# Semaphore wait thresholds in the decoder layer: start offsets of o_ev and sum_done, and waits on f_split and st_ps in the front loop and the main loop

A Trainium2 kernel in raw Bass, reviewed for correctness before it was run.

## The reference

~~~python
import numpy as np
import jax
import jax.numpy as jnp
def _softmax(x, axis=-1):
    return jax.nn.softmax(x, axis=axis)
def _gelu(x):
    return jax.nn.gelu(x, approximate=True)
def _silu(x):
    return jax.nn.silu(x)
def _sigmoid(x):
    return jax.nn.sigmoid(x)
def _layernorm(x, axis=-1, eps=1e-05):
    m = jnp.mean(x, axis=axis, keepdims=True)
    v = jnp.var(x, axis=axis, keepdims=True)
    return (x - m) / jnp.sqrt(v + eps)
def _scatter_add(tgt, idx, src, axis=0):
    return tgt.at[idx].add(src)
def _segment_sum(src, seg, n):
    return jax.ops.segment_sum(src, seg, n)
kernel_name = 'mk_decoder_preln_d1_seqx_r4_8493af'
def setup_inputs(seed: int=0):
    np.random.seed(seed)
    _w = jnp.asarray
    def _rec_inputs():
        import jax
        import jax.numpy as jnp
        _rk = jax.random.key(seed)
        x = 4.136e-05 + 0.9999 * jax.random.normal(jax.random.fold_in(_rk, 1), (4, 512, 512), jnp.float32)
        _lenS = 512 - jax.random.randint(jax.random.fold_in(_rk, 7), (4,), 0, max(1, 512 // 4) + 1, jnp.int32)
        _lenS2 = 512 - jax.random.randint(jax.random.fold_in(_rk, 8), (4,), 0, max(1, 512 // 4) + 1, jnp.int32)
        _ctx_1024P = jax.random.normal(jax.random.fold_in(_rk, 11), (4, 16, 256), jnp.float32)
        _ctx_1024c = jax.random.dirichlet(jax.random.fold_in(_rk, 511), 0.3 * jnp.ones((16,), jnp.float32), (4, 512))
        _ctx_1024t = jnp.einsum('bsk,bkd->bsd', _ctx_1024c, _ctx_1024P)
        _ctx_1024t = _ctx_1024t * jax.lax.rsqrt(jnp.mean(jnp.square(_ctx_1024t)) + 1e-12) * 0.953939
        ctx_1024 = -0.000292821 + 1.00034 * (_ctx_1024t + 0.3 * jax.random.normal(jax.random.fold_in(_rk, 611), (4, 512, 256), jnp.float32))
        return (x, ctx_1024)
    x, ctx_1024 = _rec_inputs()
    def _L0_attn_setup():
        import jax, jax.numpy as jnp
        import numpy as np
        EMBED_DIM = 512
        HEADS = 16
        HEAD_DIM = EMBED_DIM // HEADS
        NEG_INF = -1e+30
        def _bitlinear(x, w):
            sw = 1.0 / jnp.clip(jnp.mean(jnp.abs(w)), 1e-05, None)
            wq = jnp.clip(jnp.round(w * sw), -1.0, 1.0) / sw
            w_eff = w + jax.lax.stop_gradient(wq - w)
            sx = 127.0 / jnp.clip(jnp.max(jnp.abs(x), axis=-1, keepdims=True), 1e-05, None)
            xq = jnp.clip(jnp.round(x * sx), -128.0, 127.0) / sx
            x_eff = x + jax.lax.stop_gradient(xq - x)
            return jnp.einsum('bse,oe->bso', x_eff, w_eff)
        key = jax.random.key(seed)
        ks = jax.random.split(key, 5)
        B, S, E = (2, 512, EMBED_DIM)
        std = 1.0 / np.sqrt(E)
        return {'x': jax.random.normal(ks[0], (B, S, E), dtype=jnp.float32), 'w_q': jax.random.normal(ks[1], (E, E), dtype=jnp.float32) * std, 'w_k': jax.random.normal(ks[2], (E, E), dtype=jnp.float32) * std, 'w_v': jax.random.normal(ks[3], (E, E), dtype=jnp.float32) * std, 'w_o': jax.random.normal(ks[4], (E, E), dtype=jnp.float32) * std}
    _L0_attn_all = _L0_attn_setup()
    _L0_attn_in = {k: v for k, v in _L0_attn_all.items() if k in ('w_q', 'w_k', 'w_v', 'w_o')}
    del _L0_attn_all
    def _L0_xattn_setup():
        import jax, jax.numpy as jnp
        import numpy as np
        import math
        B, L, DM = (2, 512, 256)
        DS, DC, EXP = (16, 4, 2)
        DI = EXP * DM
        DR = math.ceil(DM / 16)
        DT_MIN, DT_MAX, DT_FLOOR = (0.001, 0.1, 0.0001)
        def _ssm_forward(hidden_states, z, in_proj_w, conv_w, conv_b, x_proj_w, dt_proj_w, dt_proj_b, A_log, D):
            b = hidden_states.shape[0]
            x = jnp.einsum('ed,bld->bel', in_proj_w, hidden_states)
            xp = jnp.pad(x, ((0, 0), (0, 0), (DC - 1, 0)))
            xc = jax.lax.conv_general_dilated(xp, conv_w[:, None, :], window_strides=(1,), padding='VALID', dimension_numbers=('NCH', 'OIH', 'NCH'), feature_group_count=DI)
            u = jax.nn.silu(xc + conv_b[None, :, None])
            x_dbl = jnp.einsum('ke,bel->bkl', x_proj_w, u)
            dt_lo = x_dbl[:, :DR]
            Bm = x_dbl[:, DR:DR + DS]
            Cm = x_dbl[:, DR + DS:]
            delta = jax.nn.softplus(jnp.einsum('er,brl->bel', dt_proj_w, dt_lo) + dt_proj_b[None, :, None])
            A = -jnp.exp(A_log)
            def step(state, xs):
                d_t, B_t, C_t, u_t = xs
                dA = jnp.exp(d_t[..., None] * A)
                state = state * dA + (d_t * u_t)[..., None] * B_t[:, None, :]
                y_t = jnp.einsum('ben,bn->be', state, C_t)
                return (state, y_t)
            xs = (jnp.moveaxis(delta, -1, 0), jnp.moveaxis(Bm, -1, 0), jnp.moveaxis(Cm, -1, 0), jnp.moveaxis(u, -1, 0))
            state0 = jnp.zeros((b, DI, DS), delta.dtype)
            _, ys = jax.lax.scan(step, state0, xs)
            y = jnp.moveaxis(ys, 0, -1)
            y = y + D[None, :, None] * u
            y = y * jax.nn.silu(z)
            return jnp.swapaxes(y, 1, 2)
        key = jax.random.key(seed)
        ks = jax.random.split(key, 8)
        hidden_states = jax.random.normal(ks[0], (B, L, DM), jnp.float32)
        z = jax.random.normal(ks[1], (B, DI, L), jnp.float32)
        in_proj_w = jax.random.normal(ks[2], (DI, DM), jnp.float32) * DM ** (-0.5)
        conv_w = jax.random.normal(ks[3], (DI, DC), jnp.float32) * DC ** (-0.5)
        conv_b = jnp.zeros((DI,), jnp.float32)
        x_proj_w = jax.random.normal(ks[4], (DR + 2 * DS, DI), jnp.float32) * DI ** (-0.5)
        dt_std = DR ** (-0.5)
        dt_proj_w = jax.random.uniform(ks[5], (DI, DR), jnp.float32, -dt_std, dt_std)
        dt = jnp.exp(jax.random.uniform(ks[6], (DI,), jnp.float32) * (math.log(DT_MAX) - math.log(DT_MIN)) + math.log(DT_MIN))
        dt = jnp.clip(dt, DT_FLOOR)
        dt_proj_b = dt + jnp.log(-jnp.expm1(-dt))
        A_log = jnp.log(jnp.broadcast_to(jnp.arange(1, DS + 1, dtype=jnp.float32), (DI, DS)))
        D = jnp.ones((DI,), jnp.float32)
        return dict(hidden_states=hidden_states, z=z, in_proj_w=in_proj_w, conv_w=conv_w, conv_b=conv_b, x_proj_w=x_proj_w, dt_proj_w=dt_proj_w, dt_proj_b=dt_proj_b, A_log=A_log, D=D)
    _L0_xattn_all = _L0_xattn_setup()
    _L0_xattn_in = {k: v for k, v in _L0_xattn_all.items() if k in ('in_proj_w', 'conv_w', 'conv_b', 'x_proj_w', 'dt_proj_w', 'dt_proj_b', 'A_log', 'D')}
    del _L0_xattn_all
    def _L0_ffn_setup():
        import jax, jax.numpy as jnp
        import numpy as np
        HIDDEN = 512
        INTER = 352
        N_EXPERTS = 8
        TOP_K = 2
        BSZ, SEQ = (1, 512)
        key = jax.random.key(seed)
        k1, k2, k3, k4, k5 = jax.random.split(key, 5)
        scale_h = 1.0 / np.sqrt(HIDDEN)
        scale_i = 1.0 / np.sqrt(INTER)
        return {'hidden_states': jax.random.normal(k1, (BSZ, SEQ, HIDDEN), dtype=jnp.float32), 'router_w': jax.random.uniform(k2, (N_EXPERTS, HIDDEN), jnp.float32, -scale_h, scale_h), 'w_gate': jax.random.uniform(k3, (N_EXPERTS, INTER, HIDDEN), jnp.float32, -scale_h, scale_h), 'w_up': jax.random.uniform(k4, (N_EXPERTS, INTER, HIDDEN), jnp.float32, -scale_h, scale_h), 'w_down': jax.random.uniform(k5, (N_EXPERTS, HIDDEN, INTER), jnp.float32, -scale_i, scale_i)}
    _L0_ffn_all = _L0_ffn_setup()
    _L0_ffn_in = {k: v for k, v in _L0_ffn_all.items() if k in ('router_w', 'w_gate', 'w_up', 'w_down')}
    del _L0_ffn_all
    return {'x': x, 'ctx_1024': ctx_1024, 'L0_attn_w_q': _L0_attn_in['w_q'], 'L0_attn_w_k': _L0_attn_in['w_k'], 'L0_attn_w_v': _L0_attn_in['w_v'], 'L0_attn_w_o': _L0_attn_in['w_o'], 'L0_xattn_in_proj_w': _L0_xattn_in['in_proj_w'], 'L0_xattn_conv_w': _L0_xattn_in['conv_w'], 'L0_xattn_conv_b': _L0_xattn_in['conv_b'], 'L0_xattn_x_proj_w': _L0_xattn_in['x_proj_w'], 'L0_xattn_dt_proj_w': _L0_xattn_in['dt_proj_w'], 'L0_xattn_dt_proj_b': _L0_xattn_in['dt_proj_b'], 'L0_xattn_A_log': _L0_xattn_in['A_log'], 'L0_xattn_D': _L0_xattn_in['D'], 'L0_ffn_router_w': _L0_ffn_in['router_w'], 'L0_ffn_w_gate': _L0_ffn_in['w_gate'], 'L0_ffn_w_up': _L0_ffn_in['w_up'], 'L0_ffn_w_down': _L0_ffn_in['w_down']}
def reference(x, ctx_1024, L0_attn_w_q, L0_attn_w_k, L0_attn_w_v, L0_attn_w_o, L0_xattn_in_proj_w, L0_xattn_conv_w, L0_xattn_conv_b, L0_xattn_x_proj_w, L0_xattn_dt_proj_w, L0_xattn_dt_proj_b, L0_xattn_A_log, L0_xattn_D, L0_ffn_router_w, L0_ffn_w_gate, L0_ffn_w_up, L0_ffn_w_down):
    import jax
    import jax.numpy as jnp
    def _L0_attn_ref(x, w_q, w_k, w_v, w_o):
        import jax, jax.numpy as jnp
        import numpy as np
        EMBED_DIM = 512
        HEADS = 16
        HEAD_DIM = EMBED_DIM // HEADS
        NEG_INF = -1e+30
        def _bitlinear(x, w):
            sw = 1.0 / jnp.clip(jnp.mean(jnp.abs(w)), 1e-05, None)
            wq = jnp.clip(jnp.round(w * sw), -1.0, 1.0) / sw
            w_eff = w + jax.lax.stop_gradient(wq - w)
            sx = 127.0 / jnp.clip(jnp.max(jnp.abs(x), axis=-1, keepdims=True), 1e-05, None)
            xq = jnp.clip(jnp.round(x * sx), -128.0, 127.0) / sx
            x_eff = x + jax.lax.stop_gradient(xq - x)
            return jnp.einsum('bse,oe->bso', x_eff, w_eff)
        B, S, E = x.shape
        H, D = (HEADS, HEAD_DIM)
        q = _bitlinear(x, w_q).reshape(B, S, H, D).transpose(0, 2, 1, 3)
        k = _bitlinear(x, w_k).reshape(B, S, H, D).transpose(0, 2, 1, 3)
        v = _bitlinear(x, w_v).reshape(B, S, H, D).transpose(0, 2, 1, 3)
        attn = jnp.einsum('bhsd,bhtd->bhst', q, k) / np.sqrt(D).astype(np.float32)
        causal = jnp.tril(jnp.ones((S, S), dtype=bool))
        attn = jnp.where(causal[None, None], attn, NEG_INF)
        attn = jax.nn.softmax(attn, axis=-1)
        out = jnp.einsum('bhst,bhtd->bhsd', attn, v)
        out = out.transpose(0, 2, 1, 3).reshape(B, S, E)
        return _bitlinear(out, w_o)
    def _L0_xattn_ref(hidden_states, z, in_proj_w, conv_w, conv_b, x_proj_w, dt_proj_w, dt_proj_b, A_log, D):
        import jax, jax.numpy as jnp
        import numpy as np
        import math
        B, L, DM = (2, 512, 256)
        DS, DC, EXP = (16, 4, 2)
        DI = EXP * DM
        DR = math.ceil(DM / 16)
        DT_MIN, DT_MAX, DT_FLOOR = (0.001, 0.1, 0.0001)
        def _ssm_forward(hidden_states, z, in_proj_w, conv_w, conv_b, x_proj_w, dt_proj_w, dt_proj_b, A_log, D):
            b = hidden_states.shape[0]
            x = jnp.einsum('ed,bld->bel', in_proj_w, hidden_states)
            xp = jnp.pad(x, ((0, 0), (0, 0), (DC - 1, 0)))
            xc = jax.lax.conv_general_dilated(xp, conv_w[:, None, :], window_strides=(1,), padding='VALID', dimension_numbers=('NCH', 'OIH', 'NCH'), feature_group_count=DI)
            u = jax.nn.silu(xc + conv_b[None, :, None])
            x_dbl = jnp.einsum('ke,bel->bkl', x_proj_w, u)
            dt_lo = x_dbl[:, :DR]
            Bm = x_dbl[:, DR:DR + DS]
            Cm = x_dbl[:, DR + DS:]
            delta = jax.nn.softplus(jnp.einsum('er,brl->bel', dt_proj_w, dt_lo) + dt_proj_b[None, :, None])
            A = -jnp.exp(A_log)
            def step(state, xs):
                d_t, B_t, C_t, u_t = xs
                dA = jnp.exp(d_t[..., None] * A)
                state = state * dA + (d_t * u_t)[..., None] * B_t[:, None, :]
                y_t = jnp.einsum('ben,bn->be', state, C_t)
                return (state, y_t)
            xs = (jnp.moveaxis(delta, -1, 0), jnp.moveaxis(Bm, -1, 0), jnp.moveaxis(Cm, -1, 0), jnp.moveaxis(u, -1, 0))
            state0 = jnp.zeros((b, DI, DS), delta.dtype)
            _, ys = jax.lax.scan(step, state0, xs)
            y = jnp.moveaxis(ys, 0, -1)
            y = y + D[None, :, None] * u
            y = y * jax.nn.silu(z)
            return jnp.swapaxes(y, 1, 2)
        return _ssm_forward(hidden_states, z, in_proj_w, conv_w, conv_b, x_proj_w, dt_proj_w, dt_proj_b, A_log, D)
    def _L0_ffn_ref(hidden_states, router_w, w_gate, w_up, w_down):
        import jax, jax.numpy as jnp
        import numpy as np
        HIDDEN = 512
        INTER = 352
        N_EXPERTS = 8
        TOP_K = 2
        BSZ, SEQ = (1, 512)
        B, S, H = hidden_states.shape
        x = hidden_states.reshape(-1, H)
        T = x.shape[0]
        logits = jnp.einsum('th,eh->te', x.astype(jnp.float32), router_w.astype(jnp.float32))
        probs = jax.nn.softmax(logits, axis=-1)
        scores, topk_idx = jax.lax.top_k(probs, TOP_K)
        topk_w = scores / (jnp.sum(scores, axis=-1, keepdims=True) + 1e-20)
        g = jnp.einsum('th,eih->tei', x, w_gate)
        u = jnp.einsum('th,eih->tei', x, w_up)
        act = jax.nn.silu(g) * u
        y = jnp.einsum('tei,ehi->teh', act, w_down)
        comb = jnp.zeros((T, N_EXPERTS), x.dtype).at[jnp.arange(T)[:, None], topk_idx].set(topk_w.astype(x.dtype))
        out = jnp.einsum('te,teh->th', comb, y)
        return out.reshape(B, S, H)
    x = x + _L0_attn_ref(_layernorm(x, axis=-1), L0_attn_w_q, L0_attn_w_k, L0_attn_w_v, L0_attn_w_o)
    x = x + _L0_xattn_ref(ctx_1024, _layernorm(x, axis=-1), L0_xattn_in_proj_w, L0_xattn_conv_w, L0_xattn_conv_b, L0_xattn_x_proj_w, L0_xattn_dt_proj_w, L0_xattn_dt_proj_b, L0_xattn_A_log, L0_xattn_D)
    x = x + _L0_ffn_ref(_layernorm(x, axis=-1), L0_ffn_router_w, L0_ffn_w_gate, L0_ffn_w_up, L0_ffn_w_down)
    return x
_drawn_inputs = setup_inputs
def setup_inputs(seed=0):
    import zlib
    import numpy as np
    out = dict(_drawn_inputs(seed))
    spreads = {'L0_xattn_conv_b': (0.0, 0.1), 'L0_xattn_D': (1.0, 0.2)}
    factors = {'L0_xattn_dt_proj_w': 4.765}
    for name, (base, spread) in spreads.items():
        noise = np.random.default_rng([zlib.crc32(name.encode()), seed]).standard_normal(out[name].shape)
        drawn = base * np.exp(spread * noise) if base else spread * noise
        out[name] = jnp.asarray(drawn.astype(out[name].dtype))
    for name, factor in factors.items():
        out[name] = (out[name] * factor).astype(out[name].dtype)
    return out
~~~

## The kernel before

This version passed the check below.

Parts that the change does not touch are left out, as marked.

~~~python
from contextlib import ExitStack
import concourse.bass as bass
from concourse import mybir
P = 128
NB, S, E = 4, 512, 512
KT = E // P
TOK = NB * S
TT = TOK // P
TB = S // P
HD, HG = 32, 4
NG = 4
NST = 16
DCX = 256
KC = DCX // P
DC = 4
DR = 16
NBC = 2 * NST
XR = 3 * NBC + DR
TURNS = NB * NG
NE, FI = 8, 352
FK = 3
FL = FI - 2 * P
TILES = (2 * TOK) // P + NE - 1
LAST = TILES - 1
EPS = 1e-5
ROUND = 1.5 * 2.0**23
KB = 1024
W_UP = 16.0
CHUNKS = 2 * NE
FRONT_DVE, JOIN_DVE = 27, 29
ALU = mybir.AluOpType
ACT = mybir.ActivationFunctionType
AX = mybir.AxisListType.X
# ... lines 34 to 38 left out
MAX_STEP = [[m for m in range(16) if 1 + m // 3 == n] for n in range(NST)]
AT_STEP = [[i for i in range(16) if 8 + i // 2 == n] for n in range(NST)]
QZ_STEP = {3: [0], 4: [1], 10: [2], 12: [3]}
HEAD_STEP = [11, 13, 15, NST]
SUM_FIRST, SUM_LAST = 9, 14
NSUM = SUM_LAST - SUM_FIRST + 1
NACC = NST - NSUM
DELTA_STEP = [7, 9, 10, 12, 13]
MT_STEP = 7
NDA, NBS, NH, NHC, NPT = 4, 4, 3, 4, 3
class Chain:
# ... lines 50 to 63 left out
    def link(self, ins):
        self.eng.wait_ge(self.sem, self.mark(ins))
def apart(eng, steps):
    eng.sem_inc(steps, 1)
def decoder_layer(nc, x, ctx_t, w_attn_t, in_w_t, ssm_par, xp_t, dt_w_t, router_t, wg_t, wu_t, wd_t,
                  k_square, k_sel, k_shift, k_head, k_route, out):
    x_tok = x.rearrange("b (t p) c -> b p t c", p=P)
    with ExitStack() as ctx:
# ... lines 72 to 74 left out
        def psum(name, shape, dt):
            return ctx.enter_context(nc.psum_tensor(name, shape, dt))
        def sem(name):
            return ctx.enter_context(nc.semaphore(name))
# ... lines 79 to 220 left out
        slots_x = nc.dram_tensor("slots_x", (TILES * P, E), F32, kind="Internal").ap()
        slots_y = nc.dram_tensor("slots_y", (TILES * P, E), F32, kind="Internal").ap()
# ... lines 223 to 240 left out
        q_ps, q_ev, k_ps, k_ev, v_ps, v_ev, s_ps, max_done, mhl_done, mT_ps, mT_ev = map(
            sem, ("q_ps", "q_ev", "k_ps", "k_ev", "v_ps", "v_ev", "s_ps", "max_done", "mhl_done",
                  "mT_ps", "mT_ev"))
        sum_done = sem("sum_done")
        q16_done, k16_done, qz_done = sem("q16_done"), sem("k16_done"), sem("qz_done")
        st_ps, exp_done, pv_done, o_ev, dtw_ev = map(sem, ("st_ps", "exp_done", "pv_done", "o_ev", "dtw_ev"))
        main_done = sem("main_done")
        d_jx, j_used, j_quant, j_tr, j_trev, j_proj, j_x1, j_stats, j_rstd, j_silu, j_zt, j_gate = map(
            sem, ("d_jx", "j_used", "j_quant", "j_tr", "j_trev", "j_proj", "j_x1", "j_stats", "j_rstd",
                  "j_silu", "j_zt", "j_gate"))
        j_stats2, j_rstd2, j_nm2, j_norm, j_nt, j_ntev, j_lg, j_lgev = map(
            sem, ("j_stats2", "j_rstd2", "j_nm2", "j_norm", "j_nt", "j_ntev", "j_lg", "j_lgev"))
# ... lines 253 to 267 left out
        def _(sp):
# ... lines 269 to 299 left out
            for b in range(NB):
                sp.wait_ge(j_used, b + 1)
                sp.dma_start(j_x[:], x_tok[b]).then_inc(d_jx, 16)
                w, w_t, done = ((wg, wg_t, d_wg), (wu, wu_t, d_wu))[b // 2]
# ... lines 304 to 326 left out
        def _(pool):
            own = Chain(pool, pool_own)
            nc.gpsimd.memset(zeros[:], 0.0).then_inc(zeroed, 1)
            nc.gpsimd.memset(onesF[:], 1.0).then_inc(consts, 1)
            nc.gpsimd.memset(onesB[:], 1.0).then_inc(consts, 1)
            own.link(nc.gpsimd.memset(halfs[:], -0.5))
            pool.sem_inc(dBu_done, NBS)
            def deviation(b):
                pool.wait_ge(f_stats, b + 1)
                nc.gpsimd.tensor_tensor(rstd[:], vare[:], halfs[:], ALU.pow).then_inc(f_rstd, 1)
            deviation(0)
            with pool.Fori(0, NB - 1) as i:
                deviation(i + 1)
                cols = bass.ts(i, S)
                pool.wait_ge(bc_1, i + 1)
                pool.wait_ge(f_split, i)
                apart(pool, pool_steps)
                nc.gpsimd.tensor_tensor(f_r1[0:3 * NBC], xd[0:3 * NBC, cols], bcs[:, cols], ALU.subtract).then_inc(rest_1, 1)
                pool.wait_ge(bc_2, i + 1)
                apart(pool, pool_steps)
                nc.gpsimd.tensor_tensor(f_r1[2 * NBC:3 * NBC], f_r1[2 * NBC:3 * NBC], bcs[2 * NBC:, cols],
                                        ALU.subtract).then_inc(rest_2, 1)
                pool.wait_ge(rest_2, i + 1)
            def softplus_end(nx, par_, i, part):
                if part == 0:
                    pool.wait_ge(dt_u1, i)
                    own.link(nc.gpsimd.tensor_tensor(sp_ab[:], sp_u1[:], sp_one[:, 0:1].broadcast_to([P, S]), ALU.subtract))
                elif part == 1:
                    own.link(nc.gpsimd.tensor_tensor(sp_ex[:], sp_ex[:], sp_ab[:], ALU.subtract))
                elif part == 2:
                    pool.wait_ge(dt_relu, i)
# ... lines 358 to 366 left out
            for part in range(5):
                softplus_end(0, 0, 1, part)
            with pool.Fori(0, TURNS // 2) as pair:
              own.turn(pair, 8)
              for c in range(2):
                it = pair * 2 + c
                pool.wait_ge(du_done, it + 1)
                for n in range(NST):
                    pool.wait_ge(B_ev, it * NST + n + 2)
                    pool.wait_ge(scan_done, it * NST + n + 1)
                    nc.gpsimd.tensor_tensor(dBu[:, n % NDA], du[:, c], Bs[:, n % NBS],
                                            ALU.mult).then_inc(dBu_done, 1)
                    if n in DELTA_STEP:
                        softplus_end((it + 1) % TURNS, 1 - c, it + 2, DELTA_STEP.index(n))
            own.ended(TURNS // 2)
            pool.wait_ge(du_done, TURNS + 1)
            pool.sem_inc(main_done, 1)
            def rstd_1(b):
# ... lines 385 to 412 left out
        def _(act):
            own = Chain(act, act_own)
            for free, count in ((B_ev, 1), (exp_done, 1), (y_ev, 1), (f_trev, 2), (f_rowev, 1), (f_inev, 2),
                                (f_xdev, 1), (f_silu, 2), (j_trev, 2), (j_ntev, 2), (d_ey[0], 16),
                                (d_ey[1], 16)):
                act.sem_inc(free, count)
            def magnitudes(w):
                act.wait_ge(d_w[w], 16)
# ... lines 421 to 431 left out
            def bc_first(b):
                act.wait_ge(f_xdev, b + 2)
                apart(act, act_steps)
                nc.scalar.activation(bcs[:, bass.ts(b, S)], xd[0:3 * NBC, bass.ts(b, S)], ACT.Copy).then_inc(bc_1, 1)
            def bc_second(b):
                act.wait_ge(rest_1, b + 1)
                apart(act, act_steps)
                for rows in (slice(NBC, 2 * NBC), slice(2 * NBC, 3 * NBC)):
                    ins = nc.scalar.activation(bcs[rows, bass.ts(b, S)], f_r1[rows], ACT.Copy)
                ins.then_inc(bc_2, 1)
            def bc_third(b):
                act.wait_ge(rest_2, b + 1)
                apart(act, act_steps)
                nc.scalar.activation(bcs[2 * NBC:, bass.ts(b, S)], f_r1[2 * NBC:3 * NBC], ACT.Copy).then_inc(f_split, 1)
            def silu_u(b, g):
                act.wait_ge(f_conv, b * NG + g + 1)
                nc.scalar.activation(uy[:, b * NG + g], f_cv[:, g % 2], ACT.Silu).then_inc(f_silu, 1)
            def take_xd(b):
                act.wait_ge(f_xd, b + 1)
                nc.scalar.activation(xd[:, bass.ts(b, S)], bank[5][0:XR, :], ACT.Copy).then_inc(f_xdev, 1)
            def front(b, before):
                take_in(b, 0)
                take_in(b, 1)
# ... lines 455 to 461 left out
                take_in(b, 3)
                if before is None:
                    magnitudes(1)
                else:
                    take_xd(before)
                    bc_first(before)
                silu_u(b, 0)
                first_tap(b, 2)
                silu_u(b, 1)
                first_tap(b, 3)
                if before is None:
                    magnitudes(2)
                else:
                    bc_second(before)
                for t in range(TB):
                    act.wait_ge(f_tr, b * TB + t + 1)
                    nc.scalar.activation(xqT[:, :, bass.ds(b * S + t * P, P)],
                                         bank[t % 2].bitcast(BF16)[:, 0:E].rearrange("p (k c) -> p k c", k=KT),
                                         ACT.Copy).then_inc(f_trev, 1)
                if before is None:
                    magnitudes(3)
                else:
                    bc_third(before)
                act.wait_ge(f_row, b + 1)
                nc.scalar.activation(scale_row[:, bass.ts(b, S)], bank[2][:], ACT.Copy).then_inc(f_rowev, 1)
# ... lines 487 to 513 left out
            act.wait_ge(d_zero, 16)
            act.wait_ge(f_split, NB)
            act.wait_ge(vf_ones, 1)
            act.wait_ge(B_ps, 1)
# ... lines 518 to 521 left out
            with act.Fori(0, TURNS) as it:
                b, g = it // NG, it % NG
                for n in range(NST):
# ... lines 525 to 527 left out
                    if n == NST - 2:
                        act.wait_ge(dt_done, it + 2)
                    act.wait_ge(scan_done, it * NST + n + 3)
                    nx = it if n < NST - 2 else it + 1
                    nc.scalar.activation(dA[:, (n + 2) % NDA], delta[:, nx % 2], ACT.Exp,
                                         scale=negA[:, nx % NG, (n + 2) % NST:(n + 2) % NST + 1]).then_inc(dA_done, 1)
                    if n == 0:
# ... lines 535 to 537 left out
                        act.wait_ge(q_ev, it + 1)
                        apart(act, act_steps)
                        nc.scalar.activation(q16[:], qf[:], ACT.Copy).then_inc(q16_done, 1)
                        act.wait_ge(k_ev, it + 1)
                        apart(act, act_steps)
                        nc.scalar.activation(k16[:], kf[:], ACT.Copy).then_inc(k16_done, 1)
                        act.wait_ge(v_ps, it + 1)
                        for t in range(TB):
                            ins = nc.scalar.activation(vf[:, t, :, 0:HD],
                                                       ps_v[:, t * P:(t + 1) * P].rearrange("p (h d) -> p h d", d=HD),
                                                       ACT.Identity, scale=dqv[:, bass.ds(b * TB + t, 1)])
                        ins.then_inc(v_ev, 1)
                    if n == 1:
                        nc.scalar.activation(dt_wc[:], dt_w[:, bass.ds((it + 1) % NG * P, P)], ACT.Copy).then_inc(dtw_ev, 1)
                    for hh in QZ_STEP.get(n, []):
                        act.wait_ge(st_ps, it * 16 + max(hh - 1, 0) * TB)
                        apart(act, act_steps)
                        nc.scalar.activation(qz[hh % 2][:], qf[:], ACT.Copy, scale=headm[:, hh:hh + 1]).then_inc(qz_done, 1)
                    if n == MT_STEP:
                        act.wait_ge(mT_ps, it + 1)
                        nc.scalar.activation(mT[0:2 * HG], ps_misc.bitcast(BF16)[0:2 * HG, 0:S], ACT.Copy).then_inc(mT_ev, 1)
                    if 4 <= n < 8:
                        softplus_mid((it + 1) % NG, it + 2, (it + 1) % 2, n - 4)
                    for i in AT_STEP[n]:
                        hh, kt = i // TB, i % TB
                        w = S - kt * P
                        act.wait_ge(st_ps, it * 16 + i + 1)
                        act.wait_ge(pv_done, it * 16 + (i + 1 if i else NPT))
                        nc.scalar.activation(pT[:, i % NPT, 0:w], ps_sc[i % 2][:, 0:w], ACT.Exp).then_inc(exp_done, 1)
                act.wait_ge(y_acc, it * NACC + NACC + NHC)
                apart(act, act_steps)
                nc.scalar.activation(uy[:, it], ps_y[:], ACT.Copy).then_inc(y_ev, 1)
            act.wait_ge(y_ev, TURNS + 1)
            act.sem_inc(main_done, 1)
            def rows_back(b, t):
# ... lines 573 to 659 left out
        def _(pe):
            mm = nc.tensor.matmul
            for free, count in ((y_acc, NHC), (pv_done, NPT), (j_zt, 1), (j_nt, 2), (e_tr, 2),
                                (e_g, 2), (e_at, 2), (e_d, 2)):
                pe.sem_inc(free, count)
            pe.wait_ge(consts, 3)
            pe.wait_ge(wabs_done, 1)
# ... lines 667 to 675 left out
            def project_xd(b):
# ... lines 677 to 680 left out
                last.then_inc(f_xd, 1)
            def front(b, before):
                project_in(b, 0)
                project_in(b, 1)
                if before is not None:
                    project_xd(before)
                project_in(b, 2)
                project_in(b, 3)
# ... lines 689 to 702 left out
            with pe.Fori(0, NB - 1) as i:
                front(i + 1, i)
            pe.wait_ge(f_trev, TT + 2)
            mm(ps_misc[:], dt_w[:, 0:P], xd[:, 0:S], start=True, stop=True).then_inc(dt_ps, 1)
            project_xd(NB - 1)
            pe.wait_ge(f_xdev, NB + 1)
            pe.wait_ge(f_split, 1)
            pe.wait_ge(wt_done, 4)
            pe.wait_ge(vf_ones, 1)
            mm(ps_B[:], sel[:, 0], bcs[:, 0:S], start=True, stop=True).then_inc(B_ps, 1)
            with pe.Fori(0, TURNS) as it:
                b, g = it // NG, it % NG
                pe.wait_ge(f_split, (it + 1) % TURNS // NG + 1)
                def accumulate(n):
                    if n == SUM_LAST:
                        pe.wait_ge(sum_done, it * NSUM + NSUM)
                    else:
                        pe.wait_ge(hC_done, it * NST + n + 3)
                    if n == 0:
                        pe.wait_ge(y_ev, it + 1)
                    for t in range(TB):
                        last = mm(ps_y[:, t * P:(t + 1) * P], hC[:, n % NHC, t * P:(t + 1) * P], identF[:],
                                  start=n == 0 and t == 0, stop=n == NST - 1, is_transpose=True, skip_group_check=True)
                    last.then_inc(y_acc, 1)
                def scores(m):
                    hh, qt = m // TB, m % TB
                    if m == 0:
                        pe.wait_ge(q16_done, it + 1)
                        pe.wait_ge(k16_done, it + 1)
                    elif m == 1:
                        pe.wait_ge(v_ev, it + 1)
                    elif m == 2:
                        pe.wait_ge(o_ev, it * HG + 1)
                    else:
                        pe.wait_ge(max_done, it * 16 + m - 2)
                    w = (qt + 1) * P
                    r = slice(hh * HD, (hh + 1) * HD)
                    mm(ps_max[m % 3][:, 0:w], q16[r, qt * P:(qt + 1) * P], k16[r, 0:w],
                       start=True, stop=False, skip_group_check=True)
                    mm(ps_max[m % 3][:, w - P:w], identB[:], maskQ[:], start=False, stop=True,
                       skip_group_check=True).then_inc(s_ps, 1)
                def scores_t(i):
                    hh, kt = i // TB, i % TB
                    if i == 0:
                        pe.wait_ge(max_done, it * 16 + 16)
                        pe.wait_ge(mT_ev, it + 1)
                    if i >= 2:
                        pe.wait_ge(exp_done, it * 16 + i)
                    w = S - kt * P
                    if kt == 0:
                        pe.wait_ge(qz_done, it * HG + hh + 1)
                    mm(ps_sc[i % 2][:, 0:w], kf[:, kt * P:(kt + 1) * P], qz[hh % 2][:, kt * P:S],
                       start=True, stop=False, skip_group_check=True)
                    mm(ps_sc[i % 2][:, 0:P], identB[:], maskK[:], start=False, stop=False, skip_group_check=True)
                    mm(ps_sc[i % 2][:, 0:w], shift[:, hh], mT[:, kt * P:S], start=False, stop=True,
                       skip_group_check=True).then_inc(st_ps, 1)
                def values(i):
                    hh, kt = i // TB, i % TB
                    pe.wait_ge(exp_done, it * 16 + i + 2)
                    if kt == 0 and hh >= 2:
                        pe.wait_ge(o_ev, it * HG + hh)
                    for qt in range(kt, TB):
                        last = mm(ps_o[hh % 2][:, qt * (HD + 1):(qt + 1) * (HD + 1)], pT[:, i % NPT, (qt - kt) * P:(qt - kt + 1) * P],
                                  vf[:, kt, hh], start=kt == 0 and qt == 0, stop=kt == qt, skip_group_check=True)
                    last.then_inc(pv_done, 1)
                for n in range(NST):
                    pe.wait_ge(B_ev, it * NST + n + 2)
                    b_n = b if n < NST - 1 else (it + 1) % TURNS // NG
                    mm(ps_B[:], sel[:, (n + 1) % NST], bcs[:, bass.ds(b_n * S, S)], start=True, stop=True).then_inc(B_ps, 1)
                    pe.wait_ge(hC_done, it * NST + n + 1)
                    mm(ps_C[n % 2][:], sel[:, NST + n], bcs[:, bass.ds(b * S, S)], start=True, stop=True).then_inc(C_ps, 1)
                    if 2 <= n < SUM_FIRST + 1:
                        accumulate(n - 2)
                    if n == 4:
                        pe.wait_ge(Du_done, it + 1)
                        for t in range(TB):
                            mm(ps_y[:, t * P:(t + 1) * P], Du[:, t * P:(t + 1) * P], identF[:], start=False, stop=False,
                               is_transpose=True, skip_group_check=True)
                    if n == 0:
                        pe.wait_ge(dt_abs, it + 1)
                        pe.wait_ge(dt_relu, it + 1)
                        pe.wait_ge(o_ev, it * HG)
                        for k in range(KT):
                            last = mm(ps_misc[:], wT[:, 0, k, bass.ds(g * P, P)], xqT[:, k, bass.ds(b * S, S)],
                                      start=k == 0, stop=k == KT - 1)
                        last.then_inc(q_ps, 1)
                        pe.wait_ge(exp_done, it * 16 + 1)
                        for k in range(KT):
                            last = mm(ps_k[:], wT[:, 1, k, bass.ds(g * P, P)], xqT[:, k, bass.ds(b * S, S)],
                                      start=k == 0, stop=k == KT - 1)
                        last.then_inc(k_ps, 1)
                        for t in range(TB):
                            for k in range(KT):
                                last = mm(ps_v[:, t * P:(t + 1) * P], xqT[:, k, bass.ds(b * S + t * P, P)],
                                          wT[:, 2, k, bass.ds(g * P, P)], start=k == 0, stop=k == KT - 1)
                        last.then_inc(v_ps, 1)
                    for m in MAX_STEP[n]:
                        scores(m)
                    if n == MT_STEP:
                        pe.wait_ge(mhl_done, it + 1)
                        pe.wait_ge(dt_abs, it + 2)
                        for t in range(TB):
                            last = nc.tensor.transpose(ps_misc.bitcast(BF16)[0:2 * HG, t * P:(t + 1) * P],
                                                       mhl[:, t], identB[:])
                        last.then_inc(mT_ps, 1)
# ... lines 808 to 811 left out
                    if n == 3:
                        pe.wait_ge(q_ev, it + 1)
                        pe.wait_ge(dtw_ev, it + 1)
                        mm(ps_misc[:], dt_wc[:], xd[:, bass.ds((it + 1) % TURNS // NG * S, S)],
                           start=True, stop=True).then_inc(dt_ps, 1)
                accumulate(14)
                values(15)
                accumulate(15)
            pe.wait_ge(y_acc, TURNS * NACC + NHC)
            pe.sem_inc(main_done, 1)
            def rows_t(b):
# ... lines 823 to 829 left out
            def project(b):
                for t in range(TB):
                    pe.wait_ge(j_trev, b * TB + t + 3)
                    pe.wait_ge(j_x1, b * TB + t + 1)
                    for k in range(KT):
                        last = mm(bank[2 + t % 2][:], j_qT[:, k, t * P:(t + 1) * P], wT[:, 3, k],
                                  start=k == 0, stop=k == KT - 1)
                    last.then_inc(j_proj, 1)
            def gate_t(b, tiles):
                for t in tiles:
                    pe.wait_ge(j_silu, b * TB + t + 1)
                    pe.wait_ge(j_gate, b * TB + (t - 1 if t == 3 else 1))
                    for k in range(KT):
                        last = nc.tensor.transpose(ps_z[t % 3][:, k * P:(k + 1) * P], j_z[:, t, k * P:(k + 1) * P],
# ... lines 844 to 920 left out
                    rows_t(j + 1, c, i + 1)
                    act_t(j - 1, c)
                    gate_up(j, 1 - c, e)
                    down(j - 1, c, e_before)
            rows_t(LAST, 0, LAST // 2)
            for j in (LAST - 1, LAST):
                act_t(j - 1, (j - 1) % 2)
                gate_up(j, j % 2, expert(j))
                down(j - 1, (j - 1) % 2, expert(j - 1))
            act_t(LAST, 0)
            down(LAST, 0, expert(LAST))
        @block.vector
        def _(dve):
            own = Chain(dve, dve_own)
            v = nc.vector
            for free, count in ((scan_done, NDA), (hC_done, 2), (o_ev, 1), (j_x1, 2), (j_gate, 1), (j_used, 1),
                                (j_lgev, 1), (e_trev, 1), (e_act, 2), (e_atev, 1), (e_dev, 2)):
                dve.sem_inc(free, count)
            own.link(v.memset(f_xp[:, :, 0:DC - 1], 0.0))
            dve.wait_ge(d_const, 80)
            v.tensor_copy(identF[:], c_sq[:, 0])
            v.tensor_copy(identB[:], c_sq[:, 0])
            v.tensor_copy(maskQ[:], c_sq[:, 1])
            v.tensor_copy(maskK[:], c_sq[:, 2])
            v.tensor_copy(triB[:], c_sq[:, 3])
            v.tensor_copy(shift[:], c_shift[:])
            v.tensor_copy(sel[:], c_sel[:, :, None].broadcast_to([3 * NBC, NBC, P])).then_inc(consts, 1)
            def ternary(ws, sums, w_0):
                r = slice(w_0, w_0 + ws)
                own.link(v.tensor_scalar(wstat[:, 1, r], sums, 1.0 / (E * E), 1e-5, ALU.mult, ALU.max))
                own.link(v.reciprocal(wstat[:, 2, r], wstat[:, 1, r]))
                for w in range(w_0, w_0 + ws):
                    own.link(v.tensor_scalar(w_stage[:, w], w_stage[:, w], wstat[:, 2, w:w + 1], 1.0, ALU.mult, ALU.min))
                    own.link(v.tensor_scalar(w_stage[:, w], w_stage[:, w], -1.0, ROUND, ALU.max, ALU.add))
                    v.tensor_scalar(wT[:, w], w_stage[:, w], ROUND, None, ALU.subtract).then_inc(wt_done, 1)
            def stats_x(b):
                for t in range(TB):
                    own.mark(v.bn_stats(bn6[:, t], xa[:, b * TB + t]))
                dve.wait_ge(dve_own, own.at + own.n)
                apart(dve, dve_steps)
                for t in range(TB):
                    own.mark(v.bn_aggr(mv[:, t], bn6[:, t]))
# ... lines 963 to 965 left out
            def quantise_x(b):
                dve.wait_ge(f_centred, b * TB + TB)
                own.link(v.tensor_reduce(amax[:], f_xc[:], AX, ALU.max, apply_absolute_value=True))
                dve.wait_ge(f_rstd, b + 1)
                own.link(v.tensor_tensor(clip[:], amax[:], rstd[:], ALU.mult))
                own.link(v.tensor_scalar(clip[:], clip[:], 1e-5, None, ALU.max))
                own.mark(v.tensor_scalar(dq[:, bass.ts(b, TB)], clip[:], 1.0 / 127, None, ALU.mult))
                own.link(v.reciprocal(tmp4[:], clip[:]))
# ... lines 974 to 988 left out
            def split_bc(b):
                dve.wait_ge(f_xdev, b + 2)
                apart(dve, dve_steps)
                cols = bass.ts(b, S)
                own.link(v.tensor_copy(bcs[:, cols], xd[0:3 * NBC, cols]))
                own.link(v.tensor_tensor(f_r1[0:3 * NBC], xd[0:3 * NBC, cols], bcs[:, cols], ALU.subtract))
                apart(dve, dve_steps)
                own.mark(v.tensor_copy(bcs[NBC:2 * NBC, cols], f_r1[NBC:2 * NBC]))
                own.link(v.tensor_copy(bcs[2 * NBC:, cols], f_r1[2 * NBC:3 * NBC]))
                own.link(v.tensor_tensor(f_r1[2 * NBC:3 * NBC], f_r1[2 * NBC:3 * NBC], bcs[2 * NBC:, cols], ALU.subtract))
                apart(dve, dve_steps)
                v.tensor_copy(bcs[2 * NBC:, cols], f_r1[2 * NBC:3 * NBC]).then_inc(f_split, 1)
            def front(b):
                stats_x(b)
# ... lines 1003 to 1020 left out
                front(i + 1)
            own.ended(NB - 1)
            own.link(v.tensor_scalar(dqv[:], dq[:], wstat[:, 1, 2:3], None, ALU.mult))
            split_bc(NB - 1)
            v.memset(mT[:], 0.0)
            v.memset(vf[:, :, :, HD:], 1.0).then_inc(vf_ones, 1)
            with dve.Fori(0, TURNS) as it:
                own.turn(it, 1 + HG)
                b, g = it // NG, it % NG
                def times_C(n):
                    dve.wait_ge(scan_done, it * NST + n + 1 + NDA)
                    dve.wait_ge(C_ps, it * NST + n + 1)
                    before = n - NHC + (NST if n < NHC else 0)
                    if SUM_FIRST - 1 <= before < SUM_LAST:
                        if n < NHC:
                            dve.wait_ge(sum_done, it * NSUM)
                        else:
                            dve.wait_ge(sum_done, it * NSUM + before - SUM_FIRST + 2)
                    elif n < NHC:
                        dve.wait_ge(y_acc, it * NACC + NHC - (NST - 1 - before))
                    else:
                        dve.wait_ge(y_acc, it * NACC + NHC + before + 1)
                    v.tensor_tensor(hC[:, n % NHC], h[:, n % NH], ps_C[n % 2][:], ALU.mult).then_inc(hC_done, 1)
                def add_before(n):
                    dve.wait_ge(hC_done, it * NST + n + 3)
                    if n > SUM_FIRST:
                        dve.wait_ge(sum_done, it * NSUM + n - SUM_FIRST)
                    v.tensor_tensor(hC[:, n % NHC], hC[:, n % NHC], hC[:, (n - 1) % NHC], ALU.add).then_inc(sum_done, 1)
                def head_out(hh):
                    dve.wait_ge(pv_done, it * 16 + (hh + 1) * TB + NPT)
                    po = ps_o[hh % 2][:, 0:TB * (HD + 1)].rearrange("p (t d) -> p t d", d=HD + 1)
                    own.link(v.reciprocal(rden[:, hh], po[:, :, HD]))
                    v.tensor_tensor(xa[:, bass.ts(b, TB), bass.ds(g * P + hh * HD, HD)], po[:, :, 0:HD],
                                    rden[:, hh, :, None].broadcast_to([P, TB, HD]), ALU.mult).then_inc(o_ev, 1)
                for n in range(NST):
                    dve.wait_ge(hC_done, it * NST + (n if n else 2))
                    dve.wait_ge(dA_done, it * NST + n + 1)
                    dve.wait_ge(dBu_done, it * NST + n + 1 + NBS)
                    v.tensor_tensor_scan(h[:, n % NH], dA[:, n % NDA], dBu[:, n % NDA], 0.0,
                                         ALU.mult, ALU.add).then_inc(scan_done, 1)
                    if n >= 1:
                        times_C(n - 1)
                    if SUM_FIRST <= n - 2 <= SUM_LAST:
                        add_before(n - 2)
                    if n == 0:
# ... lines 1066 to 1069 left out
                        v.tensor_tensor(kf[:], ps_k[:], scale_row[:, bass.ts(b, S)], ALU.mult).then_inc(k_ev, 1)
                    for m in MAX_STEP[n]:
                        hh, qt = m // TB, m % TB
                        dve.wait_ge(s_ps, it * 16 + m + 1)
                        v.tensor_reduce(mx[:, qt, hh:hh + 1], ps_max[m % 3][:, 0:(qt + 1) * P], AX, ALU.max).then_inc(max_done, 1)
                    if n == 6:
                        dve.wait_ge(max_done, it * 16 + 16)
                        own.link(v.tensor_copy(mhl[:, :, 0:HG], mx[:]))
                        v.tensor_tensor(mhl[:, :, HG:], mx[:], mhl[:, :, 0:HG], ALU.subtract).then_inc(mhl_done, 1)
                    if n in HEAD_STEP:
                        head_out(HEAD_STEP.index(n))
                add_before(NST - 2)
                times_C(NST - 1)
                head_out(HG - 1)
            own.ended(TURNS)
            dve.wait_ge(o_ev, TURNS * HG + 1)
            dve.sem_inc(main_done, 1)
            def stats(b, done):
                apart(dve, dve_steps)
                for t in range(TB):
                    own.mark(v.bn_stats(bn6[:, t], xa[:, b * TB + t]))
                dve.wait_ge(dve_own, own.at + own.n)
                apart(dve, dve_steps)
                for t in range(TB):
                    own.mark(v.bn_aggr(mv[:, t], bn6[:, t]))
                dve.wait_ge(dve_own, own.at + own.n)
                v.tensor_scalar(vare[:], mv[:, :, 1], EPS, None, ALU.add).then_inc(done, 1)
            def quantise(b):
                own.link(v.tensor_reduce(amax[:], xa[:, bass.ts(b, TB)], AX, ALU.max, apply_absolute_value=True))
                own.link(v.tensor_scalar(clip[:], amax[:], 1e-5, None, ALU.max))
                own.link(v.reciprocal(qs[:], clip[:]))
                own.mark(v.tensor_scalar(tmp4[:], clip[:], 1.0 / 127, wstat[:, 1, 3:4], ALU.mult, ALU.mult))
# ... lines 1102 to 1105 left out
            def residual(b, tiles):
                if 0 in tiles:
                    dve.wait_ge(d_jx, b * 16 + 16)
                for t in tiles:
                    dve.wait_ge(j_proj, b * TB + t + 1)
                    v.scalar_tensor_tensor(out=xa[:, b * TB + t], in0=bank[2 + t % 2][:], scalar=tmp4[:, t:t + 1],
                                           in1=j_x[:, t], op0=ALU.mult, op1=ALU.add).then_inc(j_x1, 1)
            def residual_stats(b):
                dve.wait_ge(j_x1, b * TB + TB + 2)
                dve.sem_inc(j_used, 1)
                stats(b, j_stats)
            def gate_mean(b):
                dve.wait_ge(j_rstd, b + 1)
                apart(dve, dve_steps)
                v.scalar_tensor_tensor(out=nmean[:], in0=mv[:, :, 0], scalar=-1.0, in1=rstd[:], op0=ALU.mult,
                                       op1=ALU.mult).then_inc(j_nm2, 1)
            def gated(b, quantised):
                dve.wait_ge(j_quant, quantised * TB)
                dve.wait_ge(j_silu, b * TB + TB)
                apart(dve, dve_steps)
                for t in range(TB):
                    dve.wait_ge(j_zt, b * TB + t + 2)
                    v.tensor_tensor(j_g[:], ps_z[t % 3][:], uy[:, b * TB + t], ALU.mult).then_inc(j_gate, 1)
                    dve.wait_ge(j_gate, b * TB + t + 2)
                    part = xa[:, bass.ts(b, TB), t * P:(t + 1) * P]
                    own.link(v.tensor_tensor(part, part, j_g[:].rearrange("p (t c) -> p t c", t=TB), ALU.add))
                stats(b, j_stats2)
            def router_mean(b):
                dve.wait_ge(j_rstd2, b + 1)
                apart(dve, dve_steps)
                v.scalar_tensor_tensor(out=nm2[:, bass.ts(b, TB)], in0=mv[:, :, 0], scalar=-1.0,
                                       in1=rs2[:, bass.ts(b, TB)], op0=ALU.mult, op1=ALU.mult).then_inc(j_nm2, 1)
            def take_logits(b):
                dve.wait_ge(j_lg, b + 1)
                apart(dve, dve_steps)
                v.tensor_copy(lg[:, bass.ts(b, TB)], bank[7][:, 0:TB * NE].rearrange("p (t e) -> p t e", e=NE)).then_inc(j_lgev, 1)
            def split_weights(c):
# ... lines 1143 to 1170 left out
            dve.wait_ge(d_route, 16)
            own.link(v.tensor_reduce(m16[:], lg[:], AX, ALU.max))
            v.tensor_tensor(pr[:], lg[:], over_e(m16), ALU.subtract).then_inc(r_c, 1)
            dve.wait_ge(r_exp, 1)
# ... lines 1175 to 1177 left out
            for t in range(TT):
                own.mark(v.max(top8[:, t], pr[:, t]))
            dve.wait_ge(dve_own, own.at)
            for t in range(TT):
# ... lines 1182 to 1259 left out
def kernel(x, ctx_1024, L0_attn_w_q, L0_attn_w_k, L0_attn_w_v, L0_attn_w_o, L0_xattn_in_proj_w, L0_xattn_conv_w,
# ... lines 1261 to 1284 left out
    a["k_sel"] = np.tile(np.eye(NBC, dtype=f), (3, 1))
# ... lines 1286 to 1292 left out
    row = np.concatenate([np.tile(np.arange(NE, dtype=f), TT), keep.ravel(), np.repeat(np.arange(TILES, dtype=f), NE)])
    a["k_route"] = np.tile(row, (P, 1))
    nc = bacc.Bacc("TRN2", target_bir_lowering=False, num_devices=1)
    arrays = {f"in_{n}": np.ascontiguousarray(v) for n, v in a.items()}
    args = {n: nc.dram_tensor(f"in_{n}", v.shape, mybir.dt.from_np(v.dtype), kind="ExternalInput").ap()
            for n, v in a.items()}
    out = nc.dram_tensor("out", (TOK, E), F32, kind="ExternalOutput").ap()
# ... lines 1300 to 1303 left out
~~~

## The change

The change makes every wait in the front and main loops ask for at least one increment, even on the first trip. `o_ev` starts one higher, at 2, and `sum_done` starts at 1. All their thresholds move up by the same one, so the ordering stays as it was. Two waits whose first threshold was zero, on `f_split` in the Pool loop and on `st_ps` for the first two heads' `qz`, are dropped because earlier waits already imply them.

~~~diff
--- before.py
+++ after.py
@@ -338,9 +338,8 @@
             with pool.Fori(0, NB - 1) as i:
                 deviation(i + 1)
                 cols = bass.ts(i, S)
                 pool.wait_ge(bc_1, i + 1)
-                pool.wait_ge(f_split, i)
                 apart(pool, pool_steps)
                 nc.gpsimd.tensor_tensor(f_r1[0:3 * NBC], xd[0:3 * NBC, cols], bcs[:, cols], ALU.subtract).then_inc(rest_1, 1)
                 pool.wait_ge(bc_2, i + 1)
                 apart(pool, pool_steps)
@@ -549,10 +548,11 @@
                         ins.then_inc(v_ev, 1)
                     if n == 1:
                         nc.scalar.activation(dt_wc[:], dt_w[:, bass.ds((it + 1) % NG * P, P)], ACT.Copy).then_inc(dtw_ev, 1)
                     for hh in QZ_STEP.get(n, []):
-                        act.wait_ge(st_ps, it * 16 + max(hh - 1, 0) * TB)
-                        apart(act, act_steps)
+                        if hh >= 2:
+                            act.wait_ge(st_ps, it * 16 + (hh - 1) * TB)
+                            apart(act, act_steps)
                         nc.scalar.activation(qz[hh % 2][:], qf[:], ACT.Copy, scale=headm[:, hh:hh + 1]).then_inc(qz_done, 1)
                     if n == MT_STEP:
                         act.wait_ge(mT_ps, it + 1)
                         nc.scalar.activation(mT[0:2 * HG], ps_misc.bitcast(BF16)[0:2 * HG, 0:S], ACT.Copy).then_inc(mT_ev, 1)
@@ -714,9 +714,9 @@
                 b, g = it // NG, it % NG
                 pe.wait_ge(f_split, (it + 1) % TURNS // NG + 1)
                 def accumulate(n):
                     if n == SUM_LAST:
-                        pe.wait_ge(sum_done, it * NSUM + NSUM)
+                        pe.wait_ge(sum_done, it * NSUM + NSUM + 1)
                     else:
                         pe.wait_ge(hC_done, it * NST + n + 3)
                     if n == 0:
                         pe.wait_ge(y_ev, it + 1)
@@ -731,9 +731,9 @@
                         pe.wait_ge(k16_done, it + 1)
                     elif m == 1:
                         pe.wait_ge(v_ev, it + 1)
                     elif m == 2:
-                        pe.wait_ge(o_ev, it * HG + 1)
+                        pe.wait_ge(o_ev, it * HG + 2)
                     else:
                         pe.wait_ge(max_done, it * 16 + m - 2)
                     w = (qt + 1) * P
                     r = slice(hh * HD, (hh + 1) * HD)
@@ -759,9 +759,9 @@
                 def values(i):
                     hh, kt = i // TB, i % TB
                     pe.wait_ge(exp_done, it * 16 + i + 2)
                     if kt == 0 and hh >= 2:
-                        pe.wait_ge(o_ev, it * HG + hh)
+                        pe.wait_ge(o_ev, it * HG + hh + 1)
                     for qt in range(kt, TB):
                         last = mm(ps_o[hh % 2][:, qt * (HD + 1):(qt + 1) * (HD + 1)], pT[:, i % NPT, (qt - kt) * P:(qt - kt + 1) * P],
                                   vf[:, kt, hh], start=kt == 0 and qt == 0, stop=kt == qt, skip_group_check=True)
                     last.then_inc(pv_done, 1)
@@ -780,9 +780,9 @@
                                is_transpose=True, skip_group_check=True)
                     if n == 0:
                         pe.wait_ge(dt_abs, it + 1)
                         pe.wait_ge(dt_relu, it + 1)
-                        pe.wait_ge(o_ev, it * HG)
+                        pe.wait_ge(o_ev, it * HG + 1)
                         for k in range(KT):
                             last = mm(ps_misc[:], wT[:, 0, k, bass.ds(g * P, P)], xqT[:, k, bass.ds(b * S, S)],
                                       start=k == 0, stop=k == KT - 1)
                         last.then_inc(q_ps, 1)
@@ -932,9 +932,9 @@
         @block.vector
         def _(dve):
             own = Chain(dve, dve_own)
             v = nc.vector
-            for free, count in ((scan_done, NDA), (hC_done, 2), (o_ev, 1), (j_x1, 2), (j_gate, 1), (j_used, 1),
+            for free, count in ((scan_done, NDA), (hC_done, 2), (o_ev, 2), (sum_done, 1), (j_x1, 2), (j_gate, 1), (j_used, 1),
                                 (j_lgev, 1), (e_trev, 1), (e_act, 2), (e_atev, 1), (e_dev, 2)):
                 dve.sem_inc(free, count)
             own.link(v.memset(f_xp[:, :, 0:DC - 1], 0.0))
             dve.wait_ge(d_const, 80)
@@ -1032,20 +1032,20 @@
                     dve.wait_ge(C_ps, it * NST + n + 1)
                     before = n - NHC + (NST if n < NHC else 0)
                     if SUM_FIRST - 1 <= before < SUM_LAST:
                         if n < NHC:
-                            dve.wait_ge(sum_done, it * NSUM)
+                            dve.wait_ge(sum_done, it * NSUM + 1)
                         else:
-                            dve.wait_ge(sum_done, it * NSUM + before - SUM_FIRST + 2)
+                            dve.wait_ge(sum_done, it * NSUM + before - SUM_FIRST + 3)
                     elif n < NHC:
                         dve.wait_ge(y_acc, it * NACC + NHC - (NST - 1 - before))
                     else:
                         dve.wait_ge(y_acc, it * NACC + NHC + before + 1)
                     v.tensor_tensor(hC[:, n % NHC], h[:, n % NH], ps_C[n % 2][:], ALU.mult).then_inc(hC_done, 1)
                 def add_before(n):
                     dve.wait_ge(hC_done, it * NST + n + 3)
                     if n > SUM_FIRST:
-                        dve.wait_ge(sum_done, it * NSUM + n - SUM_FIRST)
+                        dve.wait_ge(sum_done, it * NSUM + n - SUM_FIRST + 1)
                     v.tensor_tensor(hC[:, n % NHC], hC[:, n % NHC], hC[:, (n - 1) % NHC], ALU.add).then_inc(sum_done, 1)
                 def head_out(hh):
                     dve.wait_ge(pv_done, it * 16 + (hh + 1) * TB + NPT)
                     po = ps_o[hh % 2][:, 0:TB * (HD + 1)].rearrange("p (t d) -> p t d", d=HD + 1)
@@ -1081,9 +1081,9 @@
                 add_before(NST - 2)
                 times_C(NST - 1)
                 head_out(HG - 1)
             own.ended(TURNS)
-            dve.wait_ge(o_ev, TURNS * HG + 1)
+            dve.wait_ge(o_ev, TURNS * HG + 2)
             dve.sem_inc(main_done, 1)
             def stats(b, done):
                 apart(dve, dve_steps)
                 for t in range(TB):
~~~

## The check

The check is the build for the chip, then a run in the instruction-level simulator with its race detector on. The run must end, and the outputs must be finite and agree with the reference within bounds. The ways it can end:

A. it passes
B. a data race: two accesses to the same memory (SBUF, PSUM or DRAM) that nothing orders, a PSUM bank conflict among them
C. a semaphore race: a wait that different increments can meet, or an increment or clear that is not ordered with a wait and can change what the wait sees
D. deadlock or hang: instructions wait on each other for ever, whether the build finds the cycle, the simulator stops, or the run times out
E. NaN or inf turns up in an output or on the way
F. wrong values: finite, but they differ from the reference by more than the check allows
G. a read of memory that was never written or still holds another tile's data, or an access out of bounds
H. the build refuses the kernel: no space, an operand or instruction that the hardware rules do not allow, or a check of the builder such as low-precision accumulation
I. the chip stops the program with an error

## The review, before the run

**1. Pool loop without `f_split` (least trusted).** Pool overwrites `f_r1[0:3 * NBC]` in trip i. ScalarE's `bc_third(i-1)` reads `f_r1[2 * NBC:3 * NBC]`, and `bc_second(i-1)` reads the middle rows.
- The remaining guard is `pool.wait_ge(bc_1, i + 1)`, raised by `bc_first(i)`.
- In ScalarE's stream, `front(i + 1, i)` runs `take_xd(i)` and then `bc_first(i)`. Both come after `bc_third(i-1)` of the previous trip.
- `bc_first` also waits for `f_xdev >= i + 2`, its own engine's `take_xd(i)`.
- The Trainium skill's PSUM page says ScalarE's queue is strict FIFO and that an increment attached to an engine instruction fires on its completion. So `bc_1 = i + 1` implies `f_split >= i`.
- The kernel that passed already relies on this. `bc_2` sits only on the second of two activations, and `v_ev` only on the last of four.

The DVE's single `f_split` increment, in `split_bc(NB - 1)`, waits for `f_xdev >= NB + 1`. ScalarE raises that after `bc_third(NB - 2)`, so the order of the `f_split` increments did not depend on the removed wait.

**2. `qz` for hh 0 and 1 without `st_ps`.** The old threshold was `it * 16`, meaning all of the previous turn's `scores_t`.
- `AT_STEP[15]` holds i = 14 and 15. There ScalarE waits for `st_ps` at `(it-1)*16 + 16 = it*16` before its last Exp, a whole trip step earlier in the same stream. The dropped wait was redundant.
- `qf` is covered by `act.wait_ge(q_ev, it + 1)` at n = 0.
- For hh 2 and 3 the thresholds are still +4 and +8, so heads 0 and 1 have been consumed.
- `apart` only increments a step counter after the wait. With no wait left for it to follow, dropping it changes no ordering.

**3. `o_ev`, base 2, four increments per turn.** `head_out(hh)` of turn it leaves `2 + 4*it + hh + 1`.
- `values` with hh >= 2 needs `head_out(hh-2)`, which is `4*it + hh + 1`. This matches.
- The q projection at n = 0 asked for head 2 of the previous turn: `2 + 4*(it-1) + 3 = 4*it + 1`. This matches.
- `scores(2)` asks for head 3 of the previous turn: `4*it + 2`. This matches.
- The closing wait `TURNS * HG + 2` is the exact total.
- On trip 0 the thresholds 1 and 2 are met by the initial `sem_inc` of 2.

**4. `sum_done`, base 1, NSUM = 6 per turn.** `add_before(9..13)` runs at n = 11..15 and `add_before(14)` after the loop.
- `accumulate(14)` waits for `6*it + 7`, the whole chain.
- `add_before(n)`, n > 9, waits for `6*it + n - 8`, which is `add_before(n-1)`. For n = 10 that is `6*it + 2`.
- `times_C(12..15)` has `before` 8..11 and waits for `6*it + 2..5`, meaning `add_before(9..12)`. The DVE issues those at n = 11..14, and the waits come at n = 13, 14, 15 and after the loop. No self-wait blocks.
- `times_C(0)` and `times_C(1)` wait for `6*it + 1`, the previous turn's last add. On trip 0 the initial increment meets it.
- hC slots 2 and 3 at the turn boundary still go through `y_acc`, which is untouched.

**5. Completeness.** Every visible use of `o_ev` and `sum_done` has moved together. A missed wait in the omitted lines would be one too weak and could race. SP's post-loop loads are held behind `main_done`.

**6. Semaphore races.** All increments of `o_ev` and `sum_done` come from the DVE, in program order. The initial jump follows the same pattern as `scan_done` with NDA.

**7. Build and numerics.** No shape, dtype, bank, buffer or arithmetic changes. The register expressions gain a constant. Nothing new is read before it is written.

Chances: A 93%, B 3%, C 1.5%, D 1%, E 0.2%, F 0.5%, G 0.2%, H 0.5%, I 0.1%.

Forecast: A.

## The result

The version passed the check.

## Which parts matter

Each of these was run through the same check:

- the change without its part at lines 553 to 718 (from `act.wait_ge(st_ps, it * 16 + max(hh - 1, 0) * TB)`) of the kernel before: failed with a data race ("RaceCondition: Single-core race (core 0) / READ(hC_54) without proper synchronization with prior op WRITE(hC_54) which is DVE instruction #257, but this READ is only synchronized with DVE instructions through #254. / Prior Instruction I-4247 : DVE TensorTensor wait:S[sum_done]>=R[DVE_tmp_4244] out=[dt.float32@hC_54_set+1024:[[2048, 128], [1, 512]]] in=[dt.float32@hC_54_set+1024:[[2048, 128], [1, 512]], dt.float32@hC_54_set+512:[[2048, 128], [1, 512]]] op=AluOpType.add  update:S[sum_done]++1")
- the change without its part at lines 735 to 763 (from `pe.wait_ge(o_ev, it * HG + 1)`) of the kernel before: failed with a data race ("PsumBankConflict: PSUM bank conflict (core 0): PE WRITE(bank0) and the earlier DVE READ(bank0) both use PSUM bank 0, partitions 0-31, and nothing orders them: the earlier instruction is DVE instruction #240 and engine PE is only synchronized with DVE instructions through #237. Two engines may not access one 2048-byte PSUM bank within the same 32-partition quadrant at the same time, reads included and whether or not their bytes overlap (here partitions 0-127 on DVE and 0-127 on PE): the bank is one single-ported RAM per partition and the hardware does not")
- the change without its part at lines 936 to 1038 (from `for free, count in ((scan_done, NDA), (hC_done, 2), (o_ev, 1), (j_x1, `) of the kernel before: deadlocked ("DeadlockException: Deadlock detected! / simulate(): machine quiescent with 10 timeline(s) still parked — deadlock: /   core 0 I-1212: parked on SemWait { wait: SyncWait { sync_type: semaphore, id: 155, ant_name: Some("B_ps"), wait_mode: sem_ge_reg, wait_value: None, wait_reg: Some("Activation_tmp_1192") }, receive_overhead_ns: 4 }")

## Why

All three runs with a part left out concern `o_ev` and `sum_done`. Each of them failed, so start values and thresholds had to move together.

**`sum_done`, start 1, six adds per turn.**
- `pe.wait_ge(sum_done, it * NSUM + NSUM + 1)` asks for 6·it + 7, which only `add_before(14)` reaches.
- With the old threshold and the new start, 6·it + 6 is already met by `add_before(13)`. The run without lines 553 to 718 failed on exactly this, as a race on hC.
- The prior write in that message, with output at offset 1024 and second input at 512, is slot 2 plus slot 1. Both `add_before(10)` and `add_before(14)` have these slots, since 10 % 4 = 14 % 4 = 2. The old threshold still orders the read after `add_before(13)`, so the write is `add_before(14)`.
- In the DVE's order, `add_before(13)` is followed by the two instructions of `head_out(2)` and then `add_before(14)`. That matches the step from #254 to #257.

That part also holds the `qz` change. The run does not show `qz` itself to be critical, because the hC race is explained by the threshold alone.

**`o_ev`, start 2, four increments per turn.**
- `pe.wait_ge(o_ev, it * HG + hh + 1)` for hh = 2 asks for 4·it + 3, which is `head_out(0)` of this turn. The old 4·it + 2 holds before that head runs.
- The run without lines 735 to 763 gave a PSUM bank conflict on bank 0. Counting back from #257, #240 is the second instruction of `head_out(0)`, which reads `ps_o[0]`, and #237 is `times_C(10)`.
- #237 is also what PE's wait `hC_done, it * NST + n + 1` guarantees at n = 12.
- So the write fits `values(8)`. The call site and the bank layout are in lines left out, so this is an inference.
- `scores(2)` was weakened in the same run, but that run does not test it separately.

**The start values.** The run without lines 936 to 1038 kept `o_ev` at 1 and `sum_done` at 0, with the old `times_C` thresholds, while the other waits had moved.
- On trip 0, PE at n = 1 comes to `scores(2)`, which asks for 2. The next increment is `head_out(0)`, at n = 11 in the DVE's order.
- Before that, at n = 1, the DVE waits for the `s_ps` increment of `scores(2)`. PE and DVE therefore wait on each other.
- ScalarE is parked on `B_ps`, which PE next raises at n = 2. The printed message names only that wait; the cycle behind it comes from reading the code.
- That mix had a second trap further on. `add_before(10)` would wait for 6·it + 2 with only 6·it + 1 available, on its own engine.

**The dropped `f_split` wait.** Pool rewrites `f_r1` after `pool.wait_ge(bc_1, i + 1)`. ScalarE raises `bc_1` in `bc_first(i)`, which follows `bc_third(i-1)` in its stream, so `bc_third`'s read of `f_r1` is over. Had `bc_first` stood before the previous `bc_third`, the overwrite could have raced (not run).

**The dropped `st_ps` wait.** For heads 0 and 1 the old threshold was it·16. ScalarE already waited for that many before the last Exp of the previous turn, through `act.wait_ge(st_ps, it * 16 + i + 1)` with i = 15. Heads 2 and 3 keep their wait: `qz` has two buffers, and they overwrite those of heads 0 and 1. Dropping it there too is not run.

**Not settled.** No run isolates the q projection's `it * HG + 1`, the new thresholds in `times_C` and `add_before`, or the closing `TURNS * HG + 2`. Left at their old values they would be one increment short, by count. The pass shows that the whole is right in the simulator, not that every dropped wait has a margin.

## On a chip

No chip run is shown. Without the `f_split` wait, the order of ScalarE's read of `f_r1` before Pool's overwrite rests on ScalarE finishing in queue order; the PSUM page of the Trainium skill, "PSUM — Partial Sum Buffer", calls that queue strict FIFO and says that increments on engine instructions fire on completion. The bank placement behind the `o_ev` waits also has to hold on the chip, where the same page says a collision is not arbitrated: it raises an error, and near the edge of the overlap it can give wrong data without one.

## The review in hindsight

The forecast of A was right. The deciding step was to count `o_ev` and `sum_done` from their new start values and match each wait to one named increment: `6*it + 7` for the whole chain, and `4*it + hh + 1` for `head_out(hh-2)`. Two of the three runs with a part left out failed at places where that count leaves no slack, and the third at the start values, which the review covered with "On trip 0 the thresholds 1 and 2 are met by the initial `sem_inc` of 2".

The review ranked the `f_split` removal as the place of least trust. None of the runs shown tests that place alone. The failures shown all came from the offset counters, which the review's sections 3 and 4 treat; they say nothing about the risk of the `f_split` removal.

Section 5 rightly said that a missed wait would be one too weak and could race. It did not mention the opposite slip, a start value that is not raised, which stops the kernel as the third run shows.

## What to carry to other kernels

When a semaphore's start value changes, list every wait on it and name the increment that each threshold now means, on trip 0 and on a later trip. A threshold left behind a start raised by one is one increment too weak and can show as a race or a bank conflict; a start left behind raised thresholds can deadlock, when the next increment depends on the waiting engine. Before dropping a wait, find a wait that the same engine has already passed before the access and that implies the dropped one, and check for each access the dropped wait guarded that the signalling engine finishes it before it raises that semaphore.
